# A change to a kernel

A Trainium2 kernel in Tile for eight cores. Each change is traced through the code before it is run; then its result is given, and at the end why.

## The inputs

From the reference program:

~~~python
kernel_name = 'mk_xattn_ffn_d1_seqx_r2_feb909'
~~~

The reference program's inputs, by name, type and shape, before any split over the cores:

~~~text
x: bfloat16 [8, 512, 512]
ctx_1024: bfloat16 [8, 120, 512]
L0_xattn_Wk: bfloat16 [512, 512]
L0_xattn_Wv: bfloat16 [512, 512]
L0_xattn_bv: bfloat16 [512]
L0_xattn_Wq: bfloat16 [512, 512]
L0_xattn_bq: bfloat16 [512]
L0_xattn_Wo: bfloat16 [512, 512]
L0_xattn_bo: bfloat16 [512]
L0_ffn_Wg: bfloat16 [512, 8]
L0_ffn_bg: bfloat16 [8]
L0_ffn_W1: bfloat16 [8, 512, 512]
L0_ffn_b1: bfloat16 [8, 512]
L0_ffn_W2: bfloat16 [8, 512, 512]
L0_ffn_b2: bfloat16 [8, 512]
~~~

## The kernel

This version passes the check below.

~~~python
from concourse import mybir, bass
import concourse.tile as tile
from concourse.masks import make_identity
from concourse.libnrt import get_dma_mask_from_physical, logical_to_physical_core_id, PhysicalAddress
AF = mybir.ActivationFunctionType
ALU = mybir.AluOpType
AX = mybir.AxisListType
BF = mybir.dt.bfloat16
F32 = mybir.dt.float32
I32 = mybir.dt.int32
def input_shard_spec():
    B = ("core_a", "core_b", "hbm")
    return {"x": (B, None, None), "ctx_1024": (B, None, None)}
def kernel(tc, ins, outs):
    nc = tc.nc
    out = outs[0]
    S = 120
    with (
        tc.sbuf_pool(name="const", bufs=1) as cp,
        tc.sbuf_pool(name="wts", bufs=1) as wp,
        tc.sbuf_pool(name="act", bufs=1) as ap,
        tc.sbuf_pool(name="tmp", bufs=2) as tp,
        tc.tile_pool(name="ps", bufs=8, space=bass.MemoryType.PSUM) as pp,
    ):
        def kp_view(t):
            return t.rearrange("(k p) n -> p k n", p=128)
        ctx = ap.tile([S, 512], BF, name="ctx")
        nc.sync.dma_start(out=ctx[:], in_=ins["ctx_1024"][0])
        x = ap.tile([128, 4, 512], BF, name="x")
        nc.scalar.dma_start(out=x[:], in_=kp_view(ins["x"][0]))
        W = {}
        for i, n in enumerate(["Wk", "Wq", "Wv", "Wo"]):
            W[n] = wp.tile([128, 4, 512], BF, name="w_" + n)
            nc.sync.dma_start(out=W[n][:], in_=kp_view(ins["L0_xattn_" + n]))
        rows = cp.tile([40, 128], BF, name="rows")
        nc.scalar.dma_start(out=rows[0:32], in_=ins["L0_ffn_b1"].rearrange("e (c p) -> (e c) p", p=128))
        nc.scalar.dma_start(out=rows[32:36], in_=ins["L0_xattn_bq"].rearrange("(c p) -> c p", p=128))
        nc.scalar.dma_start(out=rows[36:40], in_=ins["L0_xattn_bv"].rearrange("(c p) -> c p", p=128))
        bo = cp.tile([1, 512], BF, name="bo")
        nc.scalar.dma_start(out=bo[:], in_=ins["L0_xattn_bo"].rearrange("(a n) -> a n", a=1))
        wg = cp.tile([128, 4, 8], BF, name="wg")
        nc.scalar.dma_start(out=wg[:], in_=kp_view(ins["L0_ffn_Wg"]))
        bg = cp.tile([128, 8], BF, name="bg")
        nc.scalar.dma_start(out=bg[:], in_=ins["L0_ffn_bg"].rearrange("(a n) -> a n", a=1).broadcast_to([128, 8]))
        b2 = cp.tile([1, 8, 512], BF, name="b2")
        nc.scalar.dma_start(out=b2[:], in_=ins["L0_ffn_b2"].rearrange("(a e) n -> a e n", a=1))
        W1 = wp.tile([128, 8, 4, 512], BF, name="W1")
        W2 = wp.tile([128, 8, 4, 512], BF, name="W2")
        for e in range(8):
            nc.sync.dma_start(out=W1[:, e], in_=kp_view(ins["L0_ffn_W1"][e]))
            nc.sync.dma_start(out=W2[:, e], in_=kp_view(ins["L0_ffn_W2"][e]))
        ident = cp.tile([128, 128], BF, name="ident")
        make_identity(nc, ident[:])
        ones = cp.tile([128, 128], BF, name="ones")
        nc.vector.memset(ones[:], 1.0)
        epsb = cp.tile([128, 1], F32, name="epsb")
        nc.vector.memset(epsb[:], 1e-5)
        ncopy = [0]
        def evac(o, i):
            ncopy[0] += 1
            if ncopy[0] % 2:
                nc.vector.tensor_copy(o, i)
            else:
                nc.scalar.copy(o, i)
        def rstd_of(dst, var):
            lnv = tp.tile([128, 4], F32, name="lnv")
            nc.scalar.activation(lnv[:], var, AF.Ln, bias=epsb[:], scale=1.0)
            nc.scalar.activation(dst, lnv[:], AF.Exp, scale=-0.5)
        def stats(src, name):
            mv = ap.tile([128, 4, 2], F32, name="mv" + name)
            for t in range(4):
                st = tp.tile([128, 6], F32, name="st")
                nc.vector.bn_stats(st[:], src[:, t])
                nc.vector.bn_aggr(mv[:, t], st[:])
            r = ap.tile([128, 4], F32, name="r" + name)
            rstd_of(r[:], mv[:, :, 1])
            return mv, r
        def psum(dt=F32, shape=(128, 512)):
            return pp.tile(list(shape), dt, name="ps", tag="ps")
        def psT():
            return pp.tile([128, 4, 128], BF, name="psT", tag="ps")
        pr = pp.tile([128, 4, 128], BF, name="psT", tag="ps")
        nc.tensor.transpose(pr[:, 0, 0:40], rows[:], ident[0:40, 0:40])
        colb = cp.tile([128, 40], F32, name="colb")
        nc.vector.tensor_copy(colb[:], pr[:, 0, 0:40])
        colbb = cp.tile([128, 40], BF, name="colbb")
        nc.vector.tensor_copy(colbb[:], pr[:, 0, 0:40])
        ctxT = ap.tile([128, 4, S], BF, name="ctxT")
        pt = psT()
        for c in range(4):
            nc.tensor.transpose(pt[:, c, 0:S], ctx[:, c * 128:(c + 1) * 128], ident[0:S, 0:S])
        nc.vector.tensor_copy(ctxT[:], pt[:, :, 0:S])
        def transposed(src, name, pool):
            d = pool.tile([128, 4, 512], BF, name=name)
            for c in range(4):
                pt = psT()
                for r in range(4):
                    nc.tensor.transpose(pt[:, r, :], src[:, r, c * 128:(c + 1) * 128], ident[:])
                evac(d[:, c], pt[:].rearrange("p a b -> p (a b)"))
            return d
        mv1, r1 = stats(x, "1")
        xn = ap.tile([128, 4, 512], BF, name="xn")
        for t in range(4):
            nc.vector.tensor_scalar(xn[:, t], x[:, t], mv1[:, t, 0:1], r1[:, t:t + 1], op0=ALU.subtract, op1=ALU.mult)
        WkT = transposed(W["Wk"], "WkT", wp)
        def proj(WT, name, bias=None):
            p = pp.tile([128, 4, 128], F32, name="psp", tag="ps")
            for ec in range(4):
                for dc in range(4):
                    nc.tensor.matmul(p[:, ec, 0:S], lhsT=WT[:, dc, ec * 128:(ec + 1) * 128], rhs=ctxT[:, dc], start=(dc == 0), stop=(dc == 3))
            d = ap.tile([128, 4, S], BF, name=name)
            if bias is None:
                nc.vector.tensor_copy(d[:], p[:, :, 0:S])
            else:
                nc.vector.tensor_tensor(d[:], p[:, :, 0:S], bias.unsqueeze(2).to_broadcast([128, 4, S]), op=ALU.add)
            return d
        kpT = proj(WkT, "kpT")
        xnT = transposed(xn, "xnT", ap)
        pA = pp.tile([128, 4, 128], F32, name="psp", tag="ps")
        for dc in range(4):
            for ec in range(4):
                nc.tensor.matmul(pA[:, dc, 0:S], lhsT=W["Wq"][:, ec, dc * 128:(dc + 1) * 128], rhs=kpT[:, ec], start=(ec == 0), stop=(ec == 3))
        A = ap.tile([128, 4, S], BF, name="A")
        nc.vector.tensor_copy(A[:], pA[:, :, 0:S])
        pc = psum()
        for ec in range(4):
            nc.tensor.matmul(pc[0:1, 0:S], lhsT=colbb[:, 32 + ec:33 + ec], rhs=kpT[:, ec], start=(ec == 0), stop=(ec == 3))
        crow = ap.tile([1, S], BF, name="crow")
        nc.vector.tensor_copy(crow[:], pc[0:1, 0:S])
        WvT = transposed(W["Wv"], "WvT", wp)
        vpT = proj(WvT, "vpT", bias=colb[:, 36:40])
        WoT = transposed(W["Wo"], "WoT", wp)
        pv = psum()
        for ec in range(4):
            nc.tensor.matmul(pv[0:S], lhsT=vpT[:, ec], rhs=WoT[:, ec], start=(ec == 0), stop=False)
        nc.tensor.matmul(pv[0:S], lhsT=ones[0:1, 0:S], rhs=bo[:], start=False, stop=True)
        vo = ap.tile([S, 512], BF, name="vo")
        nc.vector.tensor_copy(vo[:], pv[0:S])
        x2 = ap.tile([128, 4, 512], F32, name="x2")
        isq = 1.0 / (512.0 ** 0.5)
        for t in range(4):
            ps_ = psum()
            for dc in range(4):
                nc.tensor.matmul(ps_[:, 0:S], lhsT=xnT[:, dc, t * 128:(t + 1) * 128], rhs=A[:, dc], start=(dc == 0), stop=False)
            nc.tensor.matmul(ps_[:, 0:S], lhsT=ones[0:1, 0:128], rhs=crow[:], start=False, stop=True)
            mx = tp.tile([128, 1], F32, name="mx")
            nc.vector.reduce_max(mx[:], ps_[:, 0:S], axis=AX.X)
            nmx = tp.tile([128, 1], F32, name="nmx")
            nc.vector.tensor_scalar_mul(nmx[:], mx[:], -isq)
            pb = tp.tile([128, 128], BF, name="pb")
            sm = tp.tile([128, 1], F32, name="sm")
            nc.scalar.activation(pb[:, 0:S], ps_[:, 0:S], AF.Exp, bias=nmx[:], scale=isq, accum_out=sm[:])
            rs = tp.tile([128, 1], F32, name="rs")
            nc.vector.reciprocal(rs[:], sm[:])
            pT = psT()
            nc.tensor.transpose(pT[0:S, 0, :], pb[:, 0:S], ident[:])
            pbT = tp.tile([S, 128], BF, name="pbT")
            nc.vector.tensor_copy(pbT[:], pT[0:S, 0, :])
            po = psum()
            nc.tensor.matmul(po[:], lhsT=pbT[:], rhs=vo[:], start=True, stop=True)
            nc.vector.scalar_tensor_tensor(x2[:, t], po[:], rs[:], x[:, t], op0=ALU.mult, op1=ALU.add)
        mv2, r2 = stats(x2, "2")
        xn2 = ap.tile([128, 4, 512], BF, name="xn2")
        for t in range(4):
            nc.vector.tensor_scalar(xn2[:, t], x2[:, t], mv2[:, t, 0:1], r2[:, t:t + 1], op0=ALU.subtract, op1=ALU.mult)
        xn2T = transposed(xn2, "xn2T", ap)
        pg = pp.tile([128, 4, 128], F32, name="psp", tag="ps")
        for t in range(4):
            for dc in range(4):
                nc.tensor.matmul(pg[:, t, 0:8], lhsT=xn2T[:, dc, t * 128:(t + 1) * 128], rhs=wg[:, dc], start=(dc == 0), stop=(dc == 3))
        lg = ap.tile([128, 4, 8], F32, name="lg")
        nc.vector.tensor_tensor(lg[:], pg[:, :, 0:8], bg[:].unsqueeze(1).to_broadcast([128, 4, 8]), op=ALU.add)
        io8 = cp.tile([128, 8], F32, name="io8")
        nc.gpsimd.iota(io8[:], [[1, 8]], base=0, channel_multiplier=0, allow_small_or_imprecise_dtypes=True)
        oh = ap.tile([128, 4, 8], F32, name="oh")
        for t in range(4):
            m8 = tp.tile([128, 8], F32, name="m8")
            nc.vector.max(m8[:], lg[:, t])
            i8 = tp.tile([128, 8], mybir.dt.uint32, name="i8")
            nc.vector.max_index(i8[:], m8[:], lg[:, t])
            f8 = tp.tile([128, 1], F32, name="f8")
            nc.vector.tensor_copy(f8[:], i8[:, 0:1])
            nc.vector.tensor_scalar(oh[:, t], io8[:], f8[:], None, op0=ALU.is_equal)
        acc = x2
        for e in range(8):
            hT = tp.tile([128, 4, 512], BF, name="hT")
            for ic in range(4):
                p = psum()
                for dc in range(4):
                    nc.tensor.matmul(p[:], lhsT=W1[:, e, dc, ic * 128:(ic + 1) * 128], rhs=xn2T[:, dc], start=(dc == 0), stop=(dc == 3))
                nc.scalar.activation(hT[:, ic], p[:], AF.Gelu, bias=colb[:, e * 4 + ic:e * 4 + ic + 1], scale=1.0)
            for t in range(4):
                p = psum()
                for ic in range(4):
                    nc.tensor.matmul(p[:], lhsT=hT[:, ic, t * 128:(t + 1) * 128], rhs=W2[:, e, ic], start=(ic == 0), stop=False)
                nc.tensor.matmul(p[:], lhsT=ones[0:1, 0:128], rhs=b2[:, e], start=False, stop=True)
                nc.vector.scalar_tensor_tensor(acc[:, t], p[:], oh[:, t, e:e + 1], acc[:, t], op0=ALU.mult, op1=ALU.add)
        y = ap.tile([128, 4, 512], BF, name="y")
        for t in range(4):
            evac(y[:, t], acc[:, t])
        every = ap.tile([128, 8, 4, 512], BF, name="every")
        outv = out.rearrange("r (k p) n -> p r k n", p=128)
        with tc.collective(replica_groups=[list(range(8))], shared_outs=[every[:]], sems=2) as cc:
            for arm in tc.SwitchCoreId([mybir.EngineType.Pool, mybir.EngineType.SP], n=256):
                node = int(arm) // 128
                rank = arm.logical % 8
                base = arm.logical - rank
                root = logical_to_physical_core_id(base, node)
                if rank == 0:
                    tot = sum(get_dma_mask_from_physical(logical_to_physical_core_id(base + r, node), root).bit_count() for r in range(1, 8))
                    cc.wait_entry_barrier(synchronizes=[every[:]])
                    nc.sync.dma_start(out=outv[:, 0], in_=y[:])
                    for h in range(2):
                        cc.wait_inc(cc.sems[h], tot, acquire=[every[:, :, 2 * h:2 * h + 2]])
                        for k in range(2 * h, 2 * h + 2):
                            nc.sync.dma_start(out=outv[:, 1:8, k], in_=every[:, 1:8, k])
                else:
                    dst = PhysicalAddress.from_phys(root, node_id=node)
                    mask = get_dma_mask_from_physical(arm.pa.phys, root)
                    for h in range(2):
                        cc.remote_dma(every[:, rank, 2 * h:2 * h + 2], y[:, 2 * h:2 * h + 2], remote_sem=cc.sems[h], pid=dst.pnc, routing_id=dst.rid, dma_engine_mask=mask)
~~~

## The check

Each version is built for the chip and then run in the instruction-level simulator with its race detector on. The run must end, and the outputs must be finite and agree with the reference within bounds. A version can fail by a data race, a semaphore race, a deadlock, NaN or inf, wrong values, a read of memory that it has not written, or a refusal by the build. The simulator fills memory that was never written with NaN and refuses most reads of bytes that still belong to an earlier tile. Tile gives a tile its slot at its first write; tiles of one tag take their slots in the order in which the code first writes them, while other ready work may be reordered; a deadlock over slots is found when the kernel is built.

## Change 1, to the kernel above

~~~diff
--- before.py
+++ after.py
@@ -1,91 +1,113 @@
 from concourse import mybir, bass
 import concourse.tile as tile
-from concourse.masks import make_identity
+from concourse.masks import make_identity, make_upper_triangular
 from concourse.libnrt import get_dma_mask_from_physical, logical_to_physical_core_id, PhysicalAddress
 AF = mybir.ActivationFunctionType
 ALU = mybir.AluOpType
 AX = mybir.AxisListType
 BF = mybir.dt.bfloat16
+F16 = mybir.dt.float16
 F32 = mybir.dt.float32
 I32 = mybir.dt.int32
+ET = mybir.EngineType
+S = 120
+JP = 1024
 def input_shard_spec():
     B = ("core_a", "core_b", "hbm")
     return {"x": (B, None, None), "ctx_1024": (B, None, None)}
+def kp_view(t):
+    return t.rearrange("(k p) n -> p k n", p=128)
 def kernel(tc, ins, outs):
     nc = tc.nc
-    out = outs[0]
-    S = 120
     with (
         tc.sbuf_pool(name="const", bufs=1) as cp,
         tc.sbuf_pool(name="wts", bufs=1) as wp,
         tc.sbuf_pool(name="act", bufs=1) as ap,
         tc.sbuf_pool(name="tmp", bufs=2) as tp,
-        tc.tile_pool(name="ps", bufs=8, space=bass.MemoryType.PSUM) as pp,
     ):
-        def kp_view(t):
-            return t.rearrange("(k p) n -> p k n", p=128)
-        ctx = ap.tile([S, 512], BF, name="ctx")
+        body(tc, nc, ins, outs, cp, wp, ap, tp)
+def body(tc, nc, ins, outs, cp, wp, ap, tp):
+    out = outs[0]
+    ncopy = [0]
+    def evac(o, i):
+        ncopy[0] += 1
+        if ncopy[0] % 2:
+            nc.vector.tensor_copy(o, i)
+        else:
+            nc.scalar.copy(o, i)
+    x2 = ap.tile([128, 4, 512], F32, name="x2")
+    xn2 = ap.tile([128, 4, 512], BF, name="xn2")
+    rows = cp.tile([12, 128], BF, name="rows")
+    wg = cp.tile([128, 4, 8], BF, name="wg")
+    bg = cp.tile([128, 8], BF, name="bg")
+    bo = cp.tile([1, 512], BF, name="bo")
+    b1 = cp.tile([128, 2, 512], BF, name="b1")
+    b2 = cp.tile([8, 512], BF, name="b2")
+    W1 = wp.tile([128, 8, 4, 512], BF, name="W1", tag="W1")
+    W2 = wp.tile([128, 8, 2, 4, 256], BF, name="W2")
+    small = {}
+    with (
+        tc.sbuf_pool(name="attn", bufs=1) as aa,
+        tc.tile_pool(name="psA", bufs=8, space=bass.MemoryType.PSUM) as pp,
+    ):
+        ctx = aa.tile([S, 512], BF, name="ctx")
         nc.sync.dma_start(out=ctx[:], in_=ins["ctx_1024"][0])
-        x = ap.tile([128, 4, 512], BF, name="x")
+        x = aa.tile([128, 4, 512], BF, name="x")
         nc.scalar.dma_start(out=x[:], in_=kp_view(ins["x"][0]))
         W = {}
         for i, n in enumerate(["Wk", "Wq", "Wv", "Wo"]):
-            W[n] = wp.tile([128, 4, 512], BF, name="w_" + n)
+            W[n] = aa.tile([128, 4, 512], BF, name="w_" + n)
             nc.sync.dma_start(out=W[n][:], in_=kp_view(ins["L0_xattn_" + n]))
-        rows = cp.tile([40, 128], BF, name="rows")
-        nc.scalar.dma_start(out=rows[0:32], in_=ins["L0_ffn_b1"].rearrange("e (c p) -> (e c) p", p=128))
-        nc.scalar.dma_start(out=rows[32:36], in_=ins["L0_xattn_bq"].rearrange("(c p) -> c p", p=128))
-        nc.scalar.dma_start(out=rows[36:40], in_=ins["L0_xattn_bv"].rearrange("(c p) -> c p", p=128))
-        bo = cp.tile([1, 512], BF, name="bo")
-        nc.scalar.dma_start(out=bo[:], in_=ins["L0_xattn_bo"].rearrange("(a n) -> a n", a=1))
-        wg = cp.tile([128, 4, 8], BF, name="wg")
         nc.scalar.dma_start(out=wg[:], in_=kp_view(ins["L0_ffn_Wg"]))
-        bg = cp.tile([128, 8], BF, name="bg")
-        nc.scalar.dma_start(out=bg[:], in_=ins["L0_ffn_bg"].rearrange("(a n) -> a n", a=1).broadcast_to([128, 8]))
-        b2 = cp.tile([1, 8, 512], BF, name="b2")
-        nc.scalar.dma_start(out=b2[:], in_=ins["L0_ffn_b2"].rearrange("(a e) n -> a e n", a=1))
-        W1 = wp.tile([128, 8, 4, 512], BF, name="W1")
-        W2 = wp.tile([128, 8, 4, 512], BF, name="W2")
+        for i, n in enumerate(["xattn_bq", "xattn_bv", "xattn_bo"]):
+            nc.scalar.dma_start(out=rows[4 * i:4 * i + 4], in_=ins["L0_" + n].rearrange("(c p) -> c p", p=128))
+        nc.sync.dma_start(out=bo[:], in_=ins["L0_xattn_bo"].rearrange("(a n) -> a n", a=1))
+        nc.sync.dma_start(out=bg[:], in_=ins["L0_ffn_bg"].rearrange("(a n) -> a n", a=1).broadcast_to([128, 8]))
+        b1v = ins["L0_ffn_b1"].rearrange("(s j) n -> j s n", j=4)
+        for j in range(4):
+            nc.sync.dma_start(out=b1[32 * j:32 * j + 1], in_=b1v[j:j + 1])
+        nc.sync.dma_start(out=b2[:], in_=ins["L0_ffn_b2"][:, :])
         for e in range(8):
             nc.sync.dma_start(out=W1[:, e], in_=kp_view(ins["L0_ffn_W1"][e]))
-            nc.sync.dma_start(out=W2[:, e], in_=kp_view(ins["L0_ffn_W2"][e]))
+        for h in range(2):
+            for e in range(8):
+                nc.sync.dma_start(out=W2[:, e, h], in_=kp_view(ins["L0_ffn_W2"][e])[:, :, 256 * h:256 * h + 256])
         ident = cp.tile([128, 128], BF, name="ident")
         make_identity(nc, ident[:])
-        ones = cp.tile([128, 128], BF, name="ones")
+        ones = cp.tile([128, 512], BF, name="ones")
         nc.vector.memset(ones[:], 1.0)
         epsb = cp.tile([128, 1], F32, name="epsb")
         nc.vector.memset(epsb[:], 1e-5)
-        ncopy = [0]
-        def evac(o, i):
-            ncopy[0] += 1
-            if ncopy[0] % 2:
-                nc.vector.tensor_copy(o, i)
-            else:
-                nc.scalar.copy(o, i)
-        def rstd_of(dst, var):
-            lnv = tp.tile([128, 4], F32, name="lnv")
-            nc.scalar.activation(lnv[:], var, AF.Ln, bias=epsb[:], scale=1.0)
-            nc.scalar.activation(dst, lnv[:], AF.Exp, scale=-0.5)
+        iota = cp.tile([128, 512], F16, name="iota")
+        nc.gpsimd.iota(iota[:], [[1, 512]], base=0, channel_multiplier=0, allow_small_or_imprecise_dtypes=True)
+        rev = cp.tile([128, 8], F32, name="rev")
+        nc.gpsimd.iota(rev[:], [[-1, 8]], base=8, channel_multiplier=0, allow_small_or_imprecise_dtypes=True)
+        ut = cp.tile([128, 128], BF, name="ut")
+        make_upper_triangular(nc, ut[:], diag=False)
         def stats(src, name):
             mv = ap.tile([128, 4, 2], F32, name="mv" + name)
             for t in range(4):
                 st = tp.tile([128, 6], F32, name="st")
                 nc.vector.bn_stats(st[:], src[:, t])
                 nc.vector.bn_aggr(mv[:, t], st[:])
+            lnv = ap.tile([128, 4], F32, name="lnv" + name)
+            nc.scalar.activation(lnv[:], mv[:, :, 1], AF.Ln, bias=epsb[:], scale=1.0)
             r = ap.tile([128, 4], F32, name="r" + name)
-            rstd_of(r[:], mv[:, :, 1])
-            return mv, r
+            nc.scalar.activation(r[:], lnv[:], AF.Exp, scale=-0.5)
+            return mv, lnv, r
         def psum(dt=F32, shape=(128, 512)):
             return pp.tile(list(shape), dt, name="ps", tag="ps")
         def psT():
             return pp.tile([128, 4, 128], BF, name="psT", tag="ps")
-        pr = pp.tile([128, 4, 128], BF, name="psT", tag="ps")
-        nc.tensor.transpose(pr[:, 0, 0:40], rows[:], ident[0:40, 0:40])
-        colb = cp.tile([128, 40], F32, name="colb")
-        nc.vector.tensor_copy(colb[:], pr[:, 0, 0:40])
-        colbb = cp.tile([128, 40], BF, name="colbb")
-        nc.vector.tensor_copy(colbb[:], pr[:, 0, 0:40])
-        ctxT = ap.tile([128, 4, S], BF, name="ctxT")
+        def ps4():
+            return pp.tile([128, 4, 128], F32, name="psp", tag="ps")
+        pr = psT()
+        nc.tensor.transpose(pr[:, 0, 0:12], rows[:], ident[0:12, 0:12])
+        colb = cp.tile([128, 12], F32, name="colb")
+        nc.vector.tensor_copy(colb[:], pr[:, 0, 0:12])
+        colbb = cp.tile([128, 12], BF, name="colbb")
+        nc.vector.tensor_copy(colbb[:], pr[:, 0, 0:12])
+        ctxT = aa.tile([128, 4, S], BF, name="ctxT")
         pt = psT()
         for c in range(4):
             nc.tensor.transpose(pt[:, c, 0:S], ctx[:, c * 128:(c + 1) * 128], ident[0:S, 0:S])
@@ -98,46 +120,49 @@
                     nc.tensor.transpose(pt[:, r, :], src[:, r, c * 128:(c + 1) * 128], ident[:])
                 evac(d[:, c], pt[:].rearrange("p a b -> p (a b)"))
             return d
-        mv1, r1 = stats(x, "1")
-        xn = ap.tile([128, 4, 512], BF, name="xn")
+        mv1, _, r1 = stats(x, "1")
+        xn = aa.tile([128, 4, 512], BF, name="xn")
         for t in range(4):
             nc.vector.tensor_scalar(xn[:, t], x[:, t], mv1[:, t, 0:1], r1[:, t:t + 1], op0=ALU.subtract, op1=ALU.mult)
-        WkT = transposed(W["Wk"], "WkT", wp)
+        xT = transposed(x, "xT", aa)
+        xnT = transposed(xn, "xnT", aa)
+        pxg = ps4()
+        for t in range(4):
+            for dc in range(4):
+                nc.tensor.matmul(pxg[:, t, 0:8], lhsT=xT[:, dc, t * 128:(t + 1) * 128], rhs=wg[:, dc], start=(dc == 0), stop=(dc == 3))
+        for dc in range(4):
+            nc.tensor.matmul(pxg[:, 0, 8:16], lhsT=ones[:, 0:128], rhs=wg[:, dc], start=(dc == 0), stop=(dc == 3))
+        xg = ap.tile([128, 4, 8], F32, name="xg")
+        nc.vector.tensor_copy(xg[:], pxg[:, :, 0:8])
+        cs = ap.tile([128, 8], F32, name="cs")
+        nc.vector.tensor_copy(cs[:], pxg[:, 0, 8:16])
+        WkT = transposed(W["Wk"], "WkT", aa)
         def proj(WT, name, bias=None):
-            p = pp.tile([128, 4, 128], F32, name="psp", tag="ps")
+            p = ps4()
             for ec in range(4):
                 for dc in range(4):
                     nc.tensor.matmul(p[:, ec, 0:S], lhsT=WT[:, dc, ec * 128:(ec + 1) * 128], rhs=ctxT[:, dc], start=(dc == 0), stop=(dc == 3))
-            d = ap.tile([128, 4, S], BF, name=name)
+            d = aa.tile([128, 4, S], BF, name=name)
             if bias is None:
                 nc.vector.tensor_copy(d[:], p[:, :, 0:S])
             else:
                 nc.vector.tensor_tensor(d[:], p[:, :, 0:S], bias.unsqueeze(2).to_broadcast([128, 4, S]), op=ALU.add)
             return d
         kpT = proj(WkT, "kpT")
-        xnT = transposed(xn, "xnT", ap)
-        pA = pp.tile([128, 4, 128], F32, name="psp", tag="ps")
+        pA = ps4()
         for dc in range(4):
             for ec in range(4):
                 nc.tensor.matmul(pA[:, dc, 0:S], lhsT=W["Wq"][:, ec, dc * 128:(dc + 1) * 128], rhs=kpT[:, ec], start=(ec == 0), stop=(ec == 3))
-        A = ap.tile([128, 4, S], BF, name="A")
+        A = aa.tile([128, 4, S], BF, name="A")
         nc.vector.tensor_copy(A[:], pA[:, :, 0:S])
         pc = psum()
         for ec in range(4):
-            nc.tensor.matmul(pc[0:1, 0:S], lhsT=colbb[:, 32 + ec:33 + ec], rhs=kpT[:, ec], start=(ec == 0), stop=(ec == 3))
-        crow = ap.tile([1, S], BF, name="crow")
+            nc.tensor.matmul(pc[0:1, 0:S], lhsT=colbb[:, ec:ec + 1], rhs=kpT[:, ec], start=(ec == 0), stop=(ec == 3))
+        crow = aa.tile([1, S], BF, name="crow")
         nc.vector.tensor_copy(crow[:], pc[0:1, 0:S])
-        WvT = transposed(W["Wv"], "WvT", wp)
-        vpT = proj(WvT, "vpT", bias=colb[:, 36:40])
-        WoT = transposed(W["Wo"], "WoT", wp)
-        pv = psum()
-        for ec in range(4):
-            nc.tensor.matmul(pv[0:S], lhsT=vpT[:, ec], rhs=WoT[:, ec], start=(ec == 0), stop=False)
-        nc.tensor.matmul(pv[0:S], lhsT=ones[0:1, 0:S], rhs=bo[:], start=False, stop=True)
-        vo = ap.tile([S, 512], BF, name="vo")
-        nc.vector.tensor_copy(vo[:], pv[0:S])
-        x2 = ap.tile([128, 4, 512], F32, name="x2")
         isq = 1.0 / (512.0 ** 0.5)
+        pbs, rss = [], ap.tile([128, 4], F32, name="rss")
+        sm = ap.tile([128, 4], F32, name="sm")
         for t in range(4):
             ps_ = psum()
             for dc in range(4):
@@ -147,61 +172,202 @@
             nc.vector.reduce_max(mx[:], ps_[:, 0:S], axis=AX.X)
             nmx = tp.tile([128, 1], F32, name="nmx")
             nc.vector.tensor_scalar_mul(nmx[:], mx[:], -isq)
-            pb = tp.tile([128, 128], BF, name="pb")
-            sm = tp.tile([128, 1], F32, name="sm")
-            nc.scalar.activation(pb[:, 0:S], ps_[:, 0:S], AF.Exp, bias=nmx[:], scale=isq, accum_out=sm[:])
-            rs = tp.tile([128, 1], F32, name="rs")
-            nc.vector.reciprocal(rs[:], sm[:])
-            pT = psT()
-            nc.tensor.transpose(pT[0:S, 0, :], pb[:, 0:S], ident[:])
-            pbT = tp.tile([S, 128], BF, name="pbT")
-            nc.vector.tensor_copy(pbT[:], pT[0:S, 0, :])
+            pb = aa.tile([128, 128], BF, name=f"pb{t}")
+            nc.scalar.activation(pb[:, 0:S], ps_[:, 0:S], AF.Exp, bias=nmx[:], scale=isq, accum_out=sm[:, t:t + 1])
+            pbs.append(pb)
+        nc.vector.reciprocal(rss[:], sm[:])
+        pbT = aa.tile([S, 4, 128], BF, name="pbT")
+        pT = psT()
+        for t in range(4):
+            nc.tensor.transpose(pT[0:S, t, :], pbs[t][:, 0:S], ident[:])
+        nc.vector.tensor_copy(pbT[:], pT[0:S])
+        WvT = transposed(W["Wv"], "WvT", aa)
+        vpT = proj(WvT, "vpT", bias=colb[:, 4:8])
+        pU = ps4()
+        for ec in range(4):
+            for hc in range(4):
+                nc.tensor.matmul(pU[:, ec, 0:8], lhsT=W["Wo"][:, hc, ec * 128:(ec + 1) * 128], rhs=wg[:, hc], start=(hc == 0), stop=(hc == 3))
+        for hc in range(4):
+            nc.tensor.matmul(pU[0:1, 0, 8:16], lhsT=colbb[:, 8 + hc:9 + hc], rhs=wg[:, hc], start=(hc == 0), stop=(hc == 3))
+        U = aa.tile([128, 4, 8], BF, name="U")
+        nc.vector.tensor_copy(U[:], pU[:, :, 0:8])
+        boWg = aa.tile([1, 8], BF, name="boWg")
+        nc.vector.tensor_copy(boWg[:], pU[0:1, 0, 8:16])
+        WoT = transposed(W["Wo"], "WoT", aa)
+        pv = psum()
+        for ec in range(4):
+            nc.tensor.matmul(pv[0:S], lhsT=vpT[:, ec], rhs=WoT[:, ec], start=(ec == 0), stop=False)
+        nc.tensor.matmul(pv[0:S], lhsT=ones[0:1, 0:S], rhs=bo[:], start=False, stop=True)
+        pvg = psum()
+        for ec in range(4):
+            nc.tensor.matmul(pvg[0:S, 0:8], lhsT=vpT[:, ec], rhs=U[:, ec], start=(ec == 0), stop=False)
+        nc.tensor.matmul(pvg[0:S, 0:8], lhsT=ones[0:1, 0:S], rhs=boWg[:], start=False, stop=True)
+        vo = aa.tile([S, 520], BF, name="vo")
+        nc.vector.tensor_copy(vo[:, 0:512], pv[0:S])
+        nc.scalar.copy(vo[:, 512:520], pvg[0:S, 0:8])
+        pz = ps4()
+        for t in range(4):
+            nc.tensor.matmul(pz[:, t, 0:8], lhsT=pbT[:, t], rhs=vo[:, 512:520], start=True, stop=True)
             po = psum()
-            nc.tensor.matmul(po[:], lhsT=pbT[:], rhs=vo[:], start=True, stop=True)
-            nc.vector.scalar_tensor_tensor(x2[:, t], po[:], rs[:], x[:, t], op0=ALU.mult, op1=ALU.add)
-        mv2, r2 = stats(x2, "2")
-        xn2 = ap.tile([128, 4, 512], BF, name="xn2")
+            nc.tensor.matmul(po[:], lhsT=pbT[:, t], rhs=vo[:, 0:512], start=True, stop=True)
+            nc.vector.scalar_tensor_tensor(x2[:, t], po[:], rss[:, t:t + 1], x[:, t], op0=ALU.mult, op1=ALU.add)
+        z = ap.tile([128, 4, 8], F32, name="z")
+        nc.vector.tensor_tensor(z[:], pz[:, :, 0:8], rss[:].unsqueeze(2).to_broadcast([128, 4, 8]), op=ALU.mult)
+        nc.vector.tensor_tensor(z[:], z[:], xg[:], op=ALU.add)
+        mv2, lnv2, r2 = stats(x2, "2")
+        sd2 = ap.tile([128, 4], F32, name="sd2")
+        nc.scalar.activation(sd2[:], lnv2[:], AF.Exp, scale=0.5)
         for t in range(4):
             nc.vector.tensor_scalar(xn2[:, t], x2[:, t], mv2[:, t, 0:1], r2[:, t:t + 1], op0=ALU.subtract, op1=ALU.mult)
-        xn2T = transposed(xn2, "xn2T", ap)
-        pg = pp.tile([128, 4, 128], F32, name="psp", tag="ps")
-        for t in range(4):
-            for dc in range(4):
-                nc.tensor.matmul(pg[:, t, 0:8], lhsT=xn2T[:, dc, t * 128:(t + 1) * 128], rhs=wg[:, dc], start=(dc == 0), stop=(dc == 3))
-        lg = ap.tile([128, 4, 8], F32, name="lg")
-        nc.vector.tensor_tensor(lg[:], pg[:, :, 0:8], bg[:].unsqueeze(1).to_broadcast([128, 4, 8]), op=ALU.add)
-        io8 = cp.tile([128, 8], F32, name="io8")
-        nc.gpsimd.iota(io8[:], [[1, 8]], base=0, channel_multiplier=0, allow_small_or_imprecise_dtypes=True)
-        oh = ap.tile([128, 4, 8], F32, name="oh")
-        for t in range(4):
-            m8 = tp.tile([128, 8], F32, name="m8")
-            nc.vector.max(m8[:], lg[:, t])
-            i8 = tp.tile([128, 8], mybir.dt.uint32, name="i8")
-            nc.vector.max_index(i8[:], m8[:], lg[:, t])
-            f8 = tp.tile([128, 1], F32, name="f8")
-            nc.vector.tensor_copy(f8[:], i8[:, 0:1])
-            nc.vector.tensor_scalar(oh[:, t], io8[:], f8[:], None, op0=ALU.is_equal)
-        acc = x2
+        def b48(a):
+            return a.to_broadcast([128, 4, 8])
+        t1 = ap.tile([128, 4, 8], F32, name="t1")
+        nc.vector.tensor_tensor(t1[:], b48(cs[:].unsqueeze(1)), b48(mv2[:, :, 0:1]), op=ALU.mult)
+        nc.vector.tensor_tensor(z[:], z[:], t1[:], op=ALU.subtract)
+        t2 = ap.tile([128, 4, 8], F32, name="t2")
+        nc.vector.tensor_tensor(t2[:], b48(bg[:].unsqueeze(1)), b48(sd2[:].unsqueeze(2)), op=ALU.mult)
+        nc.vector.tensor_tensor(z[:], z[:], t2[:], op=ALU.add)
+        gm = ap.tile([128, 4], F32, name="gm")
+        nc.vector.tensor_reduce(gm[:], z[:], axis=AX.X, op=ALU.max)
+        nc.vector.tensor_tensor(t1[:], z[:], b48(gm[:].unsqueeze(2)), op=ALU.is_equal)
+        nc.vector.tensor_tensor(t1[:], t1[:], b48(rev[:].unsqueeze(1)), op=ALU.mult)
+        nc.vector.tensor_reduce(gm[:], t1[:], axis=AX.X, op=ALU.max)
+        oh = ap.tile([128, 4, 8], BF, name="oh")
+        nc.vector.tensor_tensor(oh[:], b48(rev[:].unsqueeze(1)), b48(gm[:].unsqueeze(2)), op=ALU.is_equal)
+        ppz = ps4()
+        pfx = ppz[:, 0, 0:32].rearrange("p (t e) -> p t e", e=8)
+        nc.tensor.matmul(ppz[:, 0, 0:32], lhsT=ut[:], rhs=oh[:].rearrange("p t e -> p (t e)"), start=True, stop=False)
+        for t in range(3):
+            nc.tensor.matmul(pfx[:, t + 1:4], lhsT=ones[:, 0:128], rhs=oh[:, t:t + 1].to_broadcast([128, 3 - t, 8]), start=False, stop=(t == 2))
+        for t in range(4):
+            nc.tensor.matmul(ppz[:, 1, 0:8], lhsT=ones[:, 0:128], rhs=oh[:, t], start=(t == 0), stop=(t == 3))
+        off = ap.tile([128, 9], F32, name="off")
+        nc.vector.memset(off[:, 0:1], 0.0)
+        z8 = ap.tile([128, 8], F32, name="z8")
+        nc.vector.memset(z8[:], 0.0)
+        nc.vector.tensor_tensor_scan(off[:, 1:9], z8[:], ppz[:, 1, 0:8], 0.0, op0=ALU.add, op1=ALU.add)
+        t3 = ap.tile([128, 4, 8], F32, name="t3")
+        nc.vector.tensor_tensor(t3[:], pfx, b48(off[:, 0:8].unsqueeze(1)), op=ALU.add)
+        nc.vector.tensor_tensor(t3[:], t3[:], oh[:], op=ALU.mult)
+        slot = ap.tile([128, 4], F32, name="slot")
+        nc.vector.tensor_reduce(slot[:], t3[:], axis=AX.X, op=ALU.add)
+        P = ap.tile([128, 4, 512], BF, name="P")
+        for t in range(4):
+            nc.vector.tensor_scalar(P[:, t], iota[:], slot[:, t:t + 1], None, op0=ALU.is_equal)
+        ireg = ap.tile([1, 32], I32, name="ireg")
+        nc.vector.tensor_scalar(ireg[:, 0:8], ppz[0:1, 1, 0:8], 1.0, None, op0=ALU.max)
+        nc.vector.tensor_scalar(ireg[:, 8:16], off[0:1, 0:8], 511.0, None, op0=ALU.min)
+        st0 = ap.tile([1, 8], F32, name="st0")
+        nc.vector.tensor_scalar(st0[:], off[0:1, 0:8], 512.0, None, op0=ALU.add)
+        nc.vector.scalar_tensor_tensor(ireg[:, 16:24], ppz[0:1, 1, 0:8], 0.5, st0[:], op0=ALU.is_gt, op1=ALU.mult)
+        pot = psT()
+        for t in range(4):
+            nc.tensor.transpose(pot[0:8, t], oh[:, t], ident[:])
+        ohT = aa.tile([8, 4, 128], BF, name="ohT")
+        nc.vector.tensor_copy(ohT[:], pot[0:8])
+        for t in range(4):
+            pb2 = psum()
+            nc.tensor.matmul(pb2[:], lhsT=ohT[:, t], rhs=b2[:], start=True, stop=True)
+            nc.vector.tensor_tensor(x2[:, t], pb2[:], x2[:, t], op=ALU.add)
+        small.update(P=P, ident=ident, ones=ones, ireg=ireg)
+    P, ident, ones, ireg = (small[k] for k in ["P", "ident", "ones", "ireg"])
+    with (
+        tc.sbuf_pool(name="moe", bufs=1) as mp,
+        tc.sbuf_pool(name="xd", bufs=4) as xp,
+        tc.tile_pool(name="psB", bufs=4, space=bass.MemoryType.PSUM) as pp,
+    ):
+        def ps2(dt=F32, shape=(128, 2, 512)):
+            return pp.tile(list(shape), dt, name="u", tag="u")
+        def load(engine, lo, n, mn, mx):
+            _, v = nc.values_load_multi_w_load_instructions(ireg[0:1, lo:lo + n], engines=[engine], min_val=mn, max_val=mx)
+            return v
+        def shapes(eng, specs):
+            hs = [eng.shape_register(i) for i in range(len(specs))]
+            for i in range(0, len(specs), 4):
+                eng.move_shape(hs[i:i + 4], specs[i:i + 4])
+            return hs
+        n_pe = load(ET.PE, 0, 8, 1, 512)
+        sh_pe = shapes(nc.tensor, [[(1, n)] for n in n_pe])
+        n_d = load(ET.DVE, 0, 8, 1, 512)
+        of_d = load(ET.DVE, 8, 8, 0, 511)
+        st_d = load(ET.DVE, 16, 8, 0, 1023)
+        n_a = load(ET.Activation, 0, 8, 1, 512)
+        of_a = load(ET.Activation, 8, 8, 0, 511)
+        spec = []
+        for e in range(0, 8, 2):
+            spec += [[(1, n_d[e]), (of_d[e], 2), (512, 2)], [(1, n_d[e]), (512, 2), (1024, 2)]]
         for e in range(8):
-            hT = tp.tile([128, 4, 512], BF, name="hT")
-            for ic in range(4):
-                p = psum()
-                for dc in range(4):
-                    nc.tensor.matmul(p[:], lhsT=W1[:, e, dc, ic * 128:(ic + 1) * 128], rhs=xn2T[:, dc], start=(dc == 0), stop=(dc == 3))
-                nc.scalar.activation(hT[:, ic], p[:], AF.Gelu, bias=colb[:, e * 4 + ic:e * 4 + ic + 1], scale=1.0)
-            for t in range(4):
-                p = psum()
-                for ic in range(4):
-                    nc.tensor.matmul(p[:], lhsT=hT[:, ic, t * 128:(t + 1) * 128], rhs=W2[:, e, ic], start=(ic == 0), stop=False)
-                nc.tensor.matmul(p[:], lhsT=ones[0:1, 0:128], rhs=b2[:, e], start=False, stop=True)
-                nc.vector.scalar_tensor_tensor(acc[:, t], p[:], oh[:, t, e:e + 1], acc[:, t], op0=ALU.mult, op1=ALU.add)
-        y = ap.tile([128, 4, 512], BF, name="y")
-        for t in range(4):
-            evac(y[:, t], acc[:, t])
-        every = ap.tile([128, 8, 4, 512], BF, name="every")
-        outv = out.rearrange("r (k p) n -> p r k n", p=128)
+            spec += [[(1, n_d[e]), (0, 2), (512, 2)], [(1, n_d[e]), (st_d[e], 2), (JP, 2)]]
+        sh_d = shapes(nc.vector, spec)
+        spec = []
+        for e in range(1, 8, 2):
+            spec += [[(1, n_a[e]), (of_a[e], 2), (512, 2)], [(1, n_a[e]), (512, 2), (1024, 2)]]
+        for e in range(8):
+            spec += [[(1, n_a[e]), (512, 2)]]
+        sh_a = shapes(nc.scalar, spec)
+        xps = []
+        for g in range(2):
+            p = ps2()
+            for c in range(2):
+                for t in range(4):
+                    nc.tensor.matmul(p[:, c], lhsT=xn2[:, t, (2 * g + c) * 128:(2 * g + c + 1) * 128], rhs=P[:, t], start=(t == 0), stop=(t == 3))
+            xps.append(p)
+        PT = mp.tile([128, 4, 512], BF, name="PT")
+        for g in range(2):
+            pt = ps2(BF, (128, 2, 512))
+            for s in range(2):
+                for t in range(4):
+                    nc.tensor.transpose(pt[:, s, t * 128:(t + 1) * 128], P[:, t, (2 * g + s) * 128:(2 * g + s + 1) * 128], ident[:])
+            nc.vector.tensor_copy(PT[:, 2 * g:2 * g + 2], pt[:])
+        hT = mp.tile([128, 8, 4, 512], BF, name="hT")
+        for e in range(8):
+            xd = []
+            for g in range(2):
+                d = xp.tile([128, 2, 2, 512], BF, name="xd")
+                src = xps[g][:].rearrange("p c n -> p (c n)").unsqueeze(1).to_broadcast([128, 2, 1024])
+                dst = d[:].rearrange("p c j n -> p (c j n)")
+                if e % 2 == 0:
+                    nc.vector.tensor_copy(dst.shape_from_register(sh_d[e + 1]), src.shape_from_register(sh_d[e]))
+                else:
+                    nc.scalar.activation(dst.shape_from_register(sh_a[e]), src.shape_from_register(sh_a[e - 1]), AF.Copy)
+                xd.append(d)
+            q = 32 * (e % 4)
+            for g in range(2):
+                p = ps2()
+                for i in range(2):
+                    o = p[:, i].shape_from_register(sh_pe[e])
+                    ic = 2 * g + i
+                    nc.tensor.matmul(o, lhsT=b1[q:q + 1, e // 4, ic * 128:(ic + 1) * 128], rhs=ones[q:q + 1, 0:512].shape_from_register(sh_pe[e]), start=True, stop=False)
+                    for dc in range(4):
+                        nc.tensor.matmul(o, lhsT=W1[:, e, dc, ic * 128:(ic + 1) * 128], rhs=xd[dc // 2][:, dc % 2, 1].shape_from_register(sh_pe[e]), start=False, stop=(dc == 3))
+                nc.scalar.activation(hT[:, e, 2 * g:2 * g + 2].rearrange("p c n -> p (c n)").shape_from_register(sh_a[8 + e]), p[:].rearrange("p c n -> p (c n)").shape_from_register(sh_a[8 + e]), AF.Gelu)
+        y = mp.tile([128, 2, 4, 256], BF, name="y")
+        for h in range(2):
+            ysT = mp.tile([128, 2, JP], BF, name=f"ysT{h}")
+            for e in range(8):
+                p = ps2()
+                for c in range(2):
+                    o = p[:, c].shape_from_register(sh_pe[e])
+                    for ic in range(4):
+                        nc.tensor.matmul(o, lhsT=W2[:, e, h, ic, c * 128:(c + 1) * 128], rhs=hT[:, e, ic].shape_from_register(sh_pe[e]), start=(ic == 0), stop=(ic == 3))
+                nc.vector.tensor_copy(ysT[:].rearrange("p c n -> p (c n)").shape_from_register(sh_d[9 + 2 * e]), p[:].rearrange("p c n -> p (c n)").unsqueeze(1).to_broadcast([128, 2, 1024]).shape_from_register(sh_d[8 + 2 * e]))
+            ys = mp.tile([128, 4, 256], BF, name=f"ys{h}")
+            pt = ps2(BF, (128, 4, 256))
+            for s in range(4):
+                for c in range(2):
+                    nc.tensor.transpose(pt[:, s, c * 128:(c + 1) * 128], ysT[:, c, 512 + s * 128:512 + (s + 1) * 128], ident[:])
+            nc.scalar.copy(ys[:], pt[:])
+            for g in range(2):
+                p = ps2(F32, (128, 2, 512))
+                for i in range(2):
+                    t = 2 * g + i
+                    for s in range(4):
+                        nc.tensor.matmul(p[:, i, 0:256], lhsT=PT[:, s, t * 128:(t + 1) * 128], rhs=ys[:, s], start=(s == 0), stop=(s == 3))
+                nc.vector.tensor_tensor(y[:, h, 2 * g:2 * g + 2], p[:, :, 0:256], x2[:, 2 * g:2 * g + 2, 256 * h:256 * h + 256], op=ALU.add)
+        every = wp.tile([128, 8, 2, 4, 256], BF, name="every", tag="W1")
+        outv = out.rearrange("r (k p) (h n) -> p r h k n", p=128, h=2)
         with tc.collective(replica_groups=[list(range(8))], shared_outs=[every[:]], sems=2) as cc:
-            for arm in tc.SwitchCoreId([mybir.EngineType.Pool, mybir.EngineType.SP], n=256):
+            for arm in tc.SwitchCoreId([ET.Pool, ET.SP], n=256):
                 node = int(arm) // 128
                 rank = arm.logical % 8
                 base = arm.logical - rank
@@ -209,13 +375,13 @@
                 if rank == 0:
                     tot = sum(get_dma_mask_from_physical(logical_to_physical_core_id(base + r, node), root).bit_count() for r in range(1, 8))
                     cc.wait_entry_barrier(synchronizes=[every[:]])
-                    nc.sync.dma_start(out=outv[:, 0], in_=y[:])
                     for h in range(2):
-                        cc.wait_inc(cc.sems[h], tot, acquire=[every[:, :, 2 * h:2 * h + 2]])
-                        for k in range(2 * h, 2 * h + 2):
-                            nc.sync.dma_start(out=outv[:, 1:8, k], in_=every[:, 1:8, k])
+                        nc.sync.dma_start(out=outv[:, 0, h], in_=y[:, h])
+                        cc.wait_inc(cc.sems[h], tot, acquire=[every[:, :, h]])
+                        for k in range(4):
+                            nc.sync.dma_start(out=outv[:, 1:8, h, k], in_=every[:, 1:8, h, k])
                 else:
                     dst = PhysicalAddress.from_phys(root, node_id=node)
                     mask = get_dma_mask_from_physical(arm.pa.phys, root)
                     for h in range(2):
-                        cc.remote_dma(every[:, rank, 2 * h:2 * h + 2], y[:, 2 * h:2 * h + 2], remote_sem=cc.sems[h], pid=dst.pnc, routing_id=dst.rid, dma_engine_mask=mask)
+                        cc.remote_dma(every[:, rank, h], y[:, h], remote_sem=cc.sems[h], pid=dst.pnc, routing_id=dst.rid, dma_engine_mask=mask)
~~~

### Trace

1. Hunks, in order.
 - Header: imports `make_upper_triangular`, adds `F16`, `ET`, `S`, `JP = 1024`; `kernel` delegates to `body`.
 - Pools: attention tiles go to `aa`/`psA` (8 slots of one bank), the expert part to `mp`, `xp` (4 slots) and `psB` (4 slots of `[128,2,512]` F32, two banks each).
 - Loads: `rows` shrinks to 12 rows, `b1` sits at partitions 0/32/64/96, `b2` becomes `[8,512]`, `W2` is split in column halves.
 - Constants: `ones` widens to 512; `iota`, `rev`, `ut` are new.
 - Attention: gate terms `xg`, `cs`, `U`, `boWg`, `z`; `pbT` is batched; `vo` gains 8 columns.
 - Routing: `oh`, `ppz`, `off`, `slot`, `P`, `ireg`; `b2` is added to `x2`.
 - Experts: shape registers, gathered `xd`, `hT`, `ysT`, `ys`, `y`.
 - Output: `every` shares tag `"W1"`, layout `r h k n`.

2. Space. PSUM: `psA` is 8 × 2 KiB; after it closes `psB` is 4 × 4 KiB = 16 KiB, exactly the 8 banks. SBUF is about 64 KiB in `wp`, under 20 in `ap`, under 10 in `cp`, and the larger of roughly 60 (`aa`) and 68 (`mp` 52 + `xp` 16): far below 208 KiB.

3. Loads. `b1` view `(s j) n -> j s n`, j=4 puts expert e=4s+j at partition 32j, row s. The reader is `b1[q:q+1, e // 4, ...]` with `q = 32 * (e % 4)`: e=0 gives (0,0), e=5 (32,1), e=7 (96,1). Only those four partitions are written and only those read. `ones[q:q+1]` starts on the same partition as the lhsT. `rows` 0–3, 4–7, 8–11 hold bq, bv, bo; readers use `colbb[:, ec]`, `colb[:, 4:8]`, `colbb[:, 8 + hc]`. These agree.

4. Gate algebra. The old logit is r2·(x2−mean)·Wg+bg. Multiplying by the positive sd gives x2·Wg − mean·colsum + bg·sd, with the same argmax. `xg` is x·Wg from `xT`; `cs` is all-ones times `wg`. For attention, `vo` = vp·Wo^T + bo, so its product with Wg needs U[e,g] = sum over n of Wo[n,e]Wg[n,g]; `lhsT=W["Wo"][:, hc, ec * 128:...]`, `rhs=wg[:, hc]` contracts n. `pvg` adds `boWg`, then `rss` scales. `sd2 = Exp(0.5*lnv)` is right. Could bf16 in `U` and `vo` flip an argmax? x is exact bf16 here, while the older path rounded all of `xn2` to bf16; only the attention term carries the new rounding. Near ties stay a residual risk.

5. PSUM groups in one bank. The Trainium skill's PSUM page says a start clears the written bits of the whole bank in the quadrants written, but not data. `pU`, `pxg`, `pz` finish each group before the next starts. In `ppz` the prefix group is `ppz[:, 0, 0:32]` with start, then `pfx[:, 1:4]`, `[2:4]`, `[3:4]` with start=False, all on columns the first set; only then does `ppz[:, 1, 0:8]` start. Sums are intact.

6. One-hot. `rev` is 8..1. `t1` is equality times `rev`, its max picks the lowest index on a tie, and `oh` has exactly one 1 per token. That matches `max_index`.

7. Slots. `diag=False` upper triangle gives an exclusive prefix over tokens in a block (the helper's body is not printed). Block t adds to blocks t+1..3. `tensor_tensor_scan` with zeros plus counts is an inclusive sum in `off[:,1:9]`, and `off[:,0:1]` is memset. `slot` is therefore a permutation of 0..511, exact in F32; `iota` in F16 holds integers to 511 exactly. All these DVE instructions take at most one PSUM tensor.

8. `ireg`: n = max(count,1); offset = min(off,511); start = (count>0.5)·(off+512). An empty expert with off=512 gives n=1, offset 511, start 0. A full expert gives n=512, off 0, start 512. The largest start is 512+511=1023, equal to the stated maximum. A nonempty expert has off+n ≤ 512.

9. Gather. Source `[(1,n),(of,2),(512,2)]`: j=0 reads 0..n, j=1 reads of..of+n, per 512-column bank. The last address is 512+511=1023 at most. Destination `[(1,n),(512,2),(1024,2)]` fills `d[:, c, j, 0:n]`; the matmul reads `xd[dc // 2][:, dc % 2, 1]` over n columns only. Indices: DVE e=0 uses sh_d[0],[1], e=6 uses [6],[7]; ACT e=1 uses sh_a[0],[1], e=7 uses [6],[7]; gelu uses 8+e. Does a read meet unwritten NaN? Gelu, the second matmul and `ysT` all use the same n, so no.

10. `psB` slots. `xps` takes two until e=7. `pt` takes the other two, then each expert's two `p` tiles take them in turn. Is there a cycle? Slots come from a free pool, each `p` is freed by its gelu, and gelu needs no later slot. The expert-7 copy of `xps` also needs no new PSUM tile; `xd` has 4 slots for 2 per expert. It progresses. The ScalarE and VectorE reads of `xps` banks would collide if simultaneous, but Tile's bank tracking serialises two engines on one bank.

11. K=1 bias matmul at partition 32, 64 or 96, followed by K=128 into the same bank. Are these different row tiles running at once? The second spans all row groups, including the first's, so they are not disjoint row tiles; PSUM writes also land in issue order per the skill's PSUM page.

12. Scatter. `[(1,n),(st,2),(1024,2)]`: j=0 writes the dump 0..n−1 (at most 0..511), j=1 writes 512+off onward. For an empty expert st=0 puts both copies in the dump. Nonempty counts total 512, so 512..1023 is fully written before `ysT[:, c, 512 + s * 128:...]` is transposed. sh_d[8+2e], [9+2e] match the order appended. Registers number 24, 16 and 8; the Trainium skill does not say how many shape registers exist, nor how Tile orders `move_shape` against users.

13. Ungather. `PT[:, s, t*128:]` holds slots by tokens; summing over s against `ys[:, s]` gives token rows. `pt` in bf16 `(128,4,256)` is one bank, and its transposes have the input dtype. `y` adds `x2` columns 256h, which already hold b2 through `ohT`. Shapes `[128,2,256]` agree.

14. Output. `every` has `W1`'s size, 32 KiB, so it takes that slot once the expert matmuls release it. Could a peer write root's slot while root still reads `W1`? `shared_outs=[every[:]]` makes the collective own the tile, and `wait_entry_barrier(synchronizes=[every[:]])` remains; the ready signal's code is not printed. `tot` and the two increments per sender are unchanged. `outv[:, 1:8, h, k]` and `every[:, 1:8, h, k]` are both `[128,7,256]`.

15. Weighing. No traced line yields a fault. The riskiest access is the read of `ysT` 512..1023, closed by the `ireg[:, 16:24]` expression together with one-hot counts summing to 512. Residual doubts are the shape-register machinery, argmax near ties and the reuse of `W1`'s slot by remote writes. The forecast is a pass.

Verdict before the run: it passes the check (chance of passing: 72 in 100).

### Result

The version was refused by the build.

~~~text
AssertionError: this matmul with shape_from_register operands is refused. Verified on hardware, with 128 partitions in rhs and in out at tile_position (0, 0): bf16 without a perf_mode; fp8 DoubleRow / DoubleRowSwInterleave without is_transpose. Got perf_mode=None, rhs dtype bfloat16, 1 partitions in rhs and 128 in out at (0, 0), is_transpose=false on TRN2
~~~

## Trying a fix

The message refuses a register-shaped matmul whose rhs has 1 partition and whose output has 128; bf16 without a perf_mode is accepted with 128 in both at (0, 0). The first expert has `q = 0`, so the `ones` row passed through `shape_from_register(sh_pe[e])` gives exactly that one partition, with one row of `b1` as lhsT. This added bias line is the fault, for all eight experts. The W1 and W2 matmuls already have 128 partitions on both sides. A repair that keeps the bias matmul register-shaped must contract 128 partitions and still select one bias row. `b1` holds four experts in each half, on partitions 0, 32, 64 and 96, and is unwritten elsewhere. Zeroing it before its loads and using a selector that is one only on partition `32 * (e % 4)` supplies this, and keeps the `n` columns.

~~~diff
--- before.py
+++ after.py
@@ -64,4 +64,9 @@
         nc.sync.dma_start(out=bo[:], in_=ins["L0_xattn_bo"].rearrange("(a n) -> a n", a=1))
         nc.sync.dma_start(out=bg[:], in_=ins["L0_ffn_bg"].rearrange("(a n) -> a n", a=1).broadcast_to([128, 8]))
+        nc.vector.memset(b1[:], 0.0)
+        sel = cp.tile([128, 4, 512], BF, name="sel")
+        nc.vector.memset(sel[:], 0.0)
+        for j in range(4):
+            nc.vector.memset(sel[32 * j:32 * j + 1, j], 1.0)
         b1v = ins["L0_ffn_b1"].rearrange("(s j) n -> j s n", j=4)
         for j in range(4):
@@ -332,5 +337,4 @@
                     nc.scalar.activation(dst.shape_from_register(sh_a[e]), src.shape_from_register(sh_a[e - 1]), AF.Copy)
                 xd.append(d)
-            q = 32 * (e % 4)
             for g in range(2):
                 p = ps2()
@@ -338,5 +342,5 @@
                     o = p[:, i].shape_from_register(sh_pe[e])
                     ic = 2 * g + i
-                    nc.tensor.matmul(o, lhsT=b1[q:q + 1, e // 4, ic * 128:(ic + 1) * 128], rhs=ones[q:q + 1, 0:512].shape_from_register(sh_pe[e]), start=True, stop=False)
+                    nc.tensor.matmul(o, lhsT=b1[:, e // 4, ic * 128:(ic + 1) * 128], rhs=sel[:, e % 4].shape_from_register(sh_pe[e]), start=True, stop=False)
                     for dc in range(4):
                         nc.tensor.matmul(o, lhsT=W1[:, e, dc, ic * 128:(ic + 1) * 128], rhs=xd[dc // 2][:, dc % 2, 1].shape_from_register(sh_pe[e]), start=False, stop=(dc == 3))
~~~

Every register-shaped matmul now has 128 partitions in rhs and output at (0, 0), in bf16 without a perf_mode. The selector multiplies one bias row by one and the other three bias rows and the zeros by zero, so no NaN enters. `sel` adds 4 KiB per partition, far within SBUF, and Tile orders the zeroing before the loads. The refusal may have hidden another in the register-shaped copies or the collective, or a near-tie in the gate; that is the main remaining risk. Chance of passing: 66 in 100.

The patched version passed the check.

The run confirms that the build accepts bias matmuls over 128 partitions and that the check passes; the patched version was not run on a chip. The patch cures the fault for the check and adds no needless order. It gives up the one-row operand: `sel` takes 4 KiB per partition, and six `memset` instructions are added. The W1 and W2 matmuls need no mending. The choice of `sel` over another zero-padded form is not singled out by the run.

## Why change 1 failed

The deciding rule comes from the builder's message: with shape-register operands, a bf16 matmul without a `perf_mode` is accepted with 128 partitions in `rhs` and in `out` at tile position (0, 0). Before the change nothing fell under it, since the starting kernel has no register-shaped matmul: its one-row bias matmul, `ones[0:1, 0:128]` with `b2[:, e]`, has static shapes.

On a chip. The build refuses this version, so no program exists and nothing reaches a chip.

The trace in hindsight. Step 11 reached the line and asked only about row tiles and write order; step 3 checked its partition match and said "These agree". Neither asked whether a register-shaped operand may span one partition. Step 12 left open the register count and the order of `move_shape`, but not the operand shape. The oddity was visible in the printed code: among the matmuls using `shape_from_register`, only the bias matmul had an `rhs` of one partition, while `xd[...]` and `hT[...]` have 128. The exact limit is known from the builder's message.

Step 15's "No traced line yields a fault" and its forecast of a pass are false: the bias matmul that steps 3 and 11 traced is the line that the build refuses. Step 2 is a little high for `attn`, which holds about 53 KiB; its 52 KiB for `moe` plus 16 for `xd` is right, and the conclusion of ample space stands. Step 4 left argmax near ties open; the patched version keeps that code and passed.

To carry over. When a change gives matmul operands register-held shapes, check each such matmul, especially one-row bias matmuls, for 128 partitions in `rhs` and `out` at tile position (0, 0), and for one of the forms that the builder's message accepts: bf16 without a `perf_mode`, or fp8 DoubleRow or DoubleRowSwInterleave without `is_transpose`.
